# A change to a kernel

A Trainium2 kernel in raw Bass. Each change is traced through the code before it is run; then its result is given, and at the end why.

## The inputs

The reference program's inputs, by name, type and shape:

~~~text
L0_attn_a_u: float32 [16, 256, 128]
L0_attn_a_A_log: float32 [64]
L0_attn_a_D: float32 [128]
L0_attn_a_C_re: float32 [128, 64]
L0_attn_a_C_im: float32 [128, 64]
L0_attn_a_log_dt: float32 [128]
L0_attn_b_W_attn: float32 [768, 128]
L0_attn_b_W_proj: float32 [128, 512]
L0_ffn_Wg: float32 [128, 8]
L0_ffn_bg: float32 [8]
L0_ffn_W1: float32 [8, 128, 256]
L0_ffn_b1: float32 [8, 256]
L0_ffn_W2: float32 [8, 256, 128]
L0_ffn_b2: float32 [8, 128]
~~~

## The kernel

This version passes the check below. Parts that the changes do not touch are left out, as marked.

~~~python
import math
from contextlib import ExitStack
from dataclasses import dataclass
import numpy as np
import concourse.bass as bass
from concourse import mybir
F32 = mybir.dt.float32
F16 = mybir.dt.float16
U32 = mybir.dt.uint32
I32 = mybir.dt.int32
ALU = mybir.AluOpType
ACT = mybir.ActivationFunctionType
AX_X = mybir.AxisListType.X
P = 128
BATCH, SEQ, D = 16, 256, 128
HALVES = SEQ // P
TILES = BATCH * HALVES
STATES = 64
EXPERTS, HIDDEN = 8, 256
HBLK = HIDDEN // P
HEADS, SETS = 16, 4
HD = D // HEADS
EPS = 1e-5
FREQ = 2 * SEQ
BANK = 512
CONV_BATCHES = 4
CONV_CHUNKS = BATCH // CONV_BATCHES
CONV_TILES = CONV_BATCHES * HALVES
FFN_TILES = 4
FFN_CHUNKS = TILES // FFN_TILES
CH = FFN_TILES * P
QUADS, LANES = 4, 4
# ... lines 33 to 40 stand in the diff
W_MIN, W_MAX, B1_MAX = 2.0 ** -3, 2.0 ** 7, 2.0 ** 13
PRODUCTS = ((0, 0), (0, 1), (1, 0))
# ... lines 43 to 49 stand in the diff
    f = np.arange(SEQ)
    ang = 2.0 * np.pi * np.outer(f, n) / FREQ
# ... lines 52 to 66 left out
def shape_constants():
# ... lines 68 to 70 left out
    keep = np.where(k <= q, 1.0, 0.0).astype(np.float32)
    return {
# ... lines 73 to 75 left out
        "c_ramp": np.tile(np.arange(SEQ, dtype=np.float32), (P, 1)),
        "c_eye": np.eye(P, dtype=np.float32),
# ... lines 78 to 84 stand in the diff
    with ExitStack() as ctx:
        build_in(nc, dr, out, ctx)
def build_in(nc, dr, out, ctx):
    def sb(name, shape, dt=F32, of=ctx):
        return of.enter_context(nc.sbuf_tensor(name, shape, dt))
    def sem(name):
        return ctx.enter_context(nc.semaphore(name))
    psum = ctx.enter_context(nc.psum_tensor("psum", [P, 8 * BANK], F32))
    def bank(n):
# ... lines 94 to 100 stand in the diff
    extent = sb("extent", [P, 4])
# ... lines 102 to 108 left out
    minus_half = sb("minus_half", [P, TILES])
# ... lines 110 to 116 stand in the diff
    w1 = sb("w1_parts", [P, 2, EXPERTS, HIDDEN], F16)
    b1 = sb("b1", [P, EXPERTS * HBLK])
    w2 = sb("w2_parts", [P, 2, EXPERTS * HBLK, D], F16)
    b2 = sb("b2", [EXPERTS, D])
    wqkv = sb("wqkv", [P, (SETS + 2) * D])
    wqkv_parts = sb("wqkv_parts", [P, 2, SETS + 2, D], F16)
    wproj = sb("wproj", [P, SETS, D])
    xt, xt_parts = sb("xt", [P, 2, CH]), sb("xt_parts", [P, 2, 2, CH], F16)
    logits, top = sb("logits", [P, 2, FFN_TILES, EXPERTS]), sb("top", [P, 2, FFN_TILES, 8])
# ... lines 126 to 129 left out
    comb_t = sb("comb_t", [EXPERTS, 2, CH])
    with ExitStack() as own:
# ... lines 132 to 143 left out
        khat = sb("khat", [P, 5, D], of=own)
        prod = sb("prod", [P, 2, 4, BANK], of=own)
# ... lines 146 to 164 stand in the diff
        hidden_parts_second = sb("hidden_parts_second", [P, HRING, 2, HBLK, CH], F16, of=own)
# ... lines 166 to 169 left out
    with ExitStack() as own:
# ... lines 171 to 181 left out
        o_h = sb("gen_out", [P, SETS * HALVES, HD], of=own)
# ... lines 183 to 189 stand in the diff
    do = nc.dram_tensor("gen_o", [BH, SETS, SEQ, HD], F32, kind="Internal").ap()
    x_tiles = dr["L0_attn_a_u"].rearrange("b (h p) m -> p (b h) m", p=P)
# ... lines 192 to 194 left out
    s_small, s_forward, s_dft, s_w1, s_w2, s_expw, s_attw = (sem(n) for n in (
        "landed_small", "landed_forward", "landed_dft", "landed_w1", "landed_w2", "landed_expert_rows",
# ... lines 197 to 203 stand in the diff
        agg: object
# ... lines 205 to 207 left out
    def new_norm(tag):
        return Norm(*(sem(f"{tag}_{n}") for n in ("bn_stats", "bn_aggr", "var_eps", "rstd", "normed")))
# ... lines 210 to 213 left out
    ktap_copied, khat_up, khat_copied = sem("ktap_copied"), sem("khat_up"), sem("khat_copied")
    scaled, qkv_scaled, high_cut, low_cut = (sem(n) for n in ("weights_scaled", "qkv_scaled", "high_cut", "low_cut"))
    transformed, multiplied, combined, inverted, conv_out = (sem(n) for n in (
        "transformed", "multiplied", "combined", "inverted", "conv_out"))
    xt_up, xt_copied, xt_high, xt_low, logit_up, routed, gap_exp = (sem(n) for n in (
        "xt_up", "xt_copied", "xt_high", "xt_low", "logits_up", "routed", "gap_exp"))
    combt_up, combt_copied, base_up, based = (sem(n) for n in ("comb_t_up", "comb_t_copied", "base_up", "based"))
# ... lines 221 to 234 stand in the diff
    g_pe, g_act, g_dve, g_dma = (sem(n) for n in ("gen_tensor", "gen_scalar", "gen_vector", "gen_dma"))
    l_in, l_p, l_v, l_t, l_a, l_out = (sem(n) for n in (
# ... lines 237 to 249 left out
    second = Experts(FFN_CHUNKS, False, stream, mixed, hidden_second, hidden_parts_second, w1, w2)
# ... lines 251 to 279 left out
    def sync_loads(e):
# ... lines 281 to 296 left out
        e.dma_start(inverse[:], dr["c_inverse"]).then_inc(s_dft, 16)
        load_x(2)
        load_x(3)
        e.dma_start(wg[:], dr["L0_ffn_Wg"]).then_inc(s_expw, 16)
        e.dma_start(bg[:], dr["L0_ffn_bg"].rearrange("(a n) -> a n", a=1).to_broadcast([P, EXPERTS]))\
         .then_inc(s_expw, 16)
        e.dma_start(expert_no[:], dr["c_expert"]).then_inc(s_expw, 16)
# ... lines 304 to 310 stand in the diff
        for ch in range(CONV_CHUNKS):
            tiles = slice(ch * CONV_TILES, (ch + 1) * CONV_TILES)
            e.wait_ge(conv_out, HALVES * (ch + 1))
            e.dma_start(kept_x[:, tiles], stream[:, tiles]).then_inc(s_kept, 16)
    FORWARD_AT = (26, 34, 42, 50)
    def scalar_taps(e):
        e.wait_ge(s_small, SMALL)
# ... lines 318 to 397 left out
        for i, (flat, (high, _)) in enumerate(CUTS):
# ... lines 399 to 404 left out
        for i, (flat, (high, low)) in enumerate(CUTS):
# ... lines 406 to 453 left out
    def vector_residual(e, ch):
        for h in range(HALVES):
# ... lines 456 to 461 stand in the diff
        gpsimd_norm_rstd(e, expert_norm, m.at + ch, ch * FFN_TILES, FFN_TILES)
    def vector_route_normed(e, m, ch):
        vector_norm_out(e, expert_norm, m.at + ch, m.x, ch * FFN_TILES, FFN_TILES)
    def tensor_xt(e, m, ch):
        n = m.at + ch
        e.wait_ge(expert_norm.out, n + 1)
        if n:
            e.wait_ge(combt_copied, n)
        for i in range(FFN_TILES):
            last = e.transpose(bank(6)[:, i * P:(i + 1) * P], normed[:, ch * FFN_TILES + i, :], eye[:])
        last.then_inc(xt_up, 1)
    def scalar_xt(e, m, ch):
# ... lines 474 to 478 left out
        if not m.whole:
            e.copy(xt_parts[:, s, 0, :], bank(6)).then_inc(xt_high, 1)
    def gpsimd_xt_low(e, m, ch):
        s = ch % 2
        e.wait_ge(xt_high, m.at + ch + 1)
        e.tensor_tensor(xt_parts[:, s, 1, :], xt[:, s, :], xt_parts[:, s, 0, :], ALU.subtract).then_inc(xt_low, 1)
# ... lines 485 to 500 stand in the diff
        for i in range(FFN_TILES):
            last = e.max(top[:, s, i, :], logits[:, s, i, :])
        last.then_inc(routed, 1)
        e.wait_ge(routed, STEPS * n + 2)
        for i in range(FFN_TILES):
            last = e.max_index(top_at[:, s, i, :], top[:, s, i, :], logits[:, s, i, :])
        last.then_inc(routed, 1)
        e.tensor_tensor(gap[:, s, :], top[:, s, :, 1], top[:, s, :, 0], ALU.subtract).then_inc(routed, 1)
# ... lines 509 to 512 left out
    def vector_combine(e, m, ch):
        n, s = m.at + ch, ch % 2
        at = STEPS * n
# ... lines 516 to 539 left out
    def tensor_comb_t(e, m, ch):
        n, s = m.at + ch, ch % 2
        e.wait_ge(routed, STEPS * n + 11)
        e.wait_ge(xt_copied, n + 1)
        if not m.whole:
            e.wait_ge(xt_high, n + 1)
        for i in range(FFN_TILES):
            last = e.transpose(bank(6)[0:EXPERTS, i * P:(i + 1) * P], comb[:, s, i, :], eye[:])
        last.then_inc(combt_up, 1)
    def scalar_comb_t(e, m, ch):
# ... lines 550 to 553 left out
        e.copy(comb_t[:, s, :], bank(6)[0:EXPERTS, :]).then_inc(combt_copied, 1)
    def tensor_base(e, m, ch):
        n, s = m.at + ch, ch % 2
# ... lines 557 to 569 stand in the diff
        if ex == 0 and not m.whole:
            e.wait_ge(xt_high, m.at + ch + 1)
            e.wait_ge(xt_low, m.at + ch + 1)
        for k in range(HBLK):
# ... lines 574 to 576 left out
            cols = slice(k * P, (k + 1) * P)
# ... lines 578 to 587 left out
        scale = 1.0 if m.whole else 1.0 / WSCALE
# ... lines 589 to 612 left out
        r, to = i % HRING, bank(4 + i % 2)
# ... lines 614 to 629 left out
        s, i, t0 = ch % 2, (m.at + ch) * EXPERTS + ex, ch * FFN_TILES
# ... lines 631 to 644 left out
    def vector_mixed_stats(e, ch, after):
        e.wait_ge(accum, after)
        vector_norm_stats(e, mixed_norm, ch, mixed, ch * FFN_TILES, FFN_TILES)
    def vector_mixed_normed(e, ch):
        vector_norm_out(e, mixed_norm, ch, mixed, ch * FFN_TILES, FFN_TILES)
# ... lines 650 to 687 left out
    def tensor_at_x(e, b):
# ... lines 689 to 696 stand in the diff
    def scalar_at_x(e, b):
        e.wait_ge(at_up, b + 1)
        if b >= 2:
            e.wait_ge(v_up, b - 1)
        e.copy(at_x[:, b % 2, 0, :], bank(at_bank(b))[:, 0:SEQ]).then_inc(at_high, 1)
    def vector_at_x(e, b):
        e.wait_ge(at_high, b + 1)
# ... lines 704 to 771 stand in the diff
                                wqkv_parts[:, w_part, SETS + 1, :], start=(i == 0), stop=(i == len(PRODUCTS) - 1))
        last.then_inc(v_up, 1)
# ... lines 774 to 886 stand in the diff
        tiles = slice(HALVES * b, HALVES * (b + 1))
# ... lines 888 to 907 stand in the diff
        e.tensor_tensor(bad[:], bad_scores[:], bad_weights[:], ALU.max).then_inc(judged, 1)
# ... lines 909 to 912 left out
        for ch in range(CONV_CHUNKS):
# ... lines 914 to 931 left out
        for ch in range(CONV_CHUNKS):
# ... lines 933 to 941 left out
        for ch in range(CONV_CHUNKS):
# ... lines 943 to 985 left out
    def tensor_first(e):
        e.wait_ge(low_cut, CONV_CHUNKS)
        e.wait_ge(s_attw, ATTW)
        for ch in range(FFN_CHUNKS):
            for ex in range(EXPERTS):
# ... lines 991 to 1010 left out
                if ch == FFN_CHUNKS - 2:
                    if ex == 2:
                        tensor_at_x(e, 0)
                    elif ex in (3, 4, 5):
# ... lines 1015 to 1020 stand in the diff
        e.wait_ge(s_expw, EXPW)
        e.wait_ge(conv_out, HALVES * CONV_CHUNKS)
        e.wait_ge(low_cut, CONV_CHUNKS)
        for ch in range(FFN_CHUNKS):
            for ex in range(EXPERTS):
# ... lines 1026 to 1032 left out
                if ch == FFN_CHUNKS - 2:
                    if ex == 2:
                        scalar_at_x(e, 0)
                    elif ex in (3, 4, 5):
# ... lines 1037 to 1042 stand in the diff
        for ch in range(FFN_CHUNKS):
            for ex in range(EXPERTS):
# ... lines 1045 to 1060 left out
                if ch == FFN_CHUNKS - 2:
                    if ex == 2:
# ... lines 1063 to 1077 stand in the diff
                if ch + 1 < FFN_CHUNKS:
                    gpsimd_route(e, first, ch + 1, ex)
# ... lines 1080 to 1093 stand in the diff
                if (ch, ex) == (0, 2):
                    tensor_count(e)
# ... lines 1096 to 1102 stand in the diff
            for ex in range(EXPERTS):
                scalar_relu(e, second, ch, ex)
# ... lines 1105 to 1107 left out
        for ch in range(FFN_CHUNKS):
# ... lines 1109 to 1120 left out
    def gpsimd_second(e):
        for ch in range(FFN_CHUNKS):
            for ex in range(EXPERTS):
                gpsimd_low(e, second, ch, ex)
                if ch + 1 < FFN_CHUNKS:
                    gpsimd_route(e, second, ch + 1, ex)
    def sync_store(e, m, ch, stored_of):
# ... lines 1128 to 1265 stand in the diff
    def tensor_general_experts(e, m, weights_landed):
        e.wait_ge(g_weights, weights_landed)
        for ch in range(FFN_CHUNKS):
# ... lines 1269 to 1276 left out
        for ch in range(FFN_CHUNKS):
# ... lines 1278 to 1283 left out
        for ch in range(FFN_CHUNKS):
# ... lines 1285 to 1296 left out
        for ch in range(FFN_CHUNKS):
# ... lines 1298 to 1341 left out
        for ch in range(FFN_CHUNKS):
# ... lines 1343 to 1466 left out
        for ch in range(FFN_CHUNKS):
# ... lines 1468 to 1518 left out
    dr = {k: nc.dram_tensor(k, a.shape, mybir.dt.from_np(a.dtype), kind="ExternalInput").ap()
          for k, a in arrays.items()}
# ... lines 1521 to 1524 left out
~~~

## The check

Each version is built for the chip and then run in the instruction-level simulator with its race detector on. The run must end, and the outputs must be finite and agree with the reference within bounds. A version can fail by a data race, a semaphore race, a deadlock, NaN or inf, wrong values, a read of memory that it has not written, or a refusal by the build. The simulator fills memory that was never written with NaN and refuses most reads of bytes that still belong to an earlier tile.

## Change 1, to the kernel above

~~~diff
--- before.py
+++ after.py
@@ -33,8 +33,13 @@
 SLOT = 32
 SCALE = 1.0 / math.sqrt(HD)
 PAIRS = SETS // 2
-UNIT = 3 * 2 * P
+TILE = 3 * BANK
 GROUPS = QUADS * PAIRS
+STEPS_B = 2 * GROUPS
+TURNS = GROUPS // 2
+PROBS = 6
+WEIGH_LAG = 4
+KEYS, SWAPPED = SETS, SETS + 1
 RDEN_MIN, RDEN_MAX = 1e-15, 1e25
 MASKED = -1e38
 WSCALE = 64.0
@@ -43,7 +48,6 @@
 HRING = 4
 LAG = 2
 ERING = 8
-SHARES = ((320, 2 * SEQ), (160, 320), (0, 160))
 ROWS = 2 * LANES * HD
 def dft_constants():
     n = np.arange(SEQ)
@@ -78,7 +82,6 @@
         "c_keep": np.concatenate([keep, keep], axis=1),
         "c_masked": np.stack([np.where(np.arange(SEQ)[None, :] <= k + P * h, 0.0, MASKED) for h in range(HALVES)],
                              axis=1).astype(np.float32),
-        "c_lanes": (np.arange(P)[:, None] // HD % LANES == np.arange(LANES)[None, :]).astype(np.float32),
         "c_expert": np.tile(np.arange(EXPERTS, dtype=np.float32), (P, FFN_TILES, 1)),
     }
 def build(nc, dr, out):
@@ -94,7 +97,7 @@
         return psum[:, n * BANK:(n + 1) * BANK]
     stream = sb("stream", [P, TILES, D])
     mixed = sb("mixed", [P, TILES, D])
-    good = sb("good", [P, BATCH + 1])
+    good = sb("good", [P, 2])
     bad = sb("bad", [1, 1], I32)
     bad_weights, bad_scores = sb("bad_weights", [1, 1]), sb("bad_scores", [1, 1])
     widest = sb("widest", [P, 2 * EXPERTS])
@@ -110,7 +113,7 @@
     eye = sb("eye", [P, P])
     ramp = sb("ramp", [P, SEQ])
     keep = sb("keep", [P, 2 * P])
-    lanes = sb("lanes", [P, LANES])
+    in_bounds = sb("in_bounds", [P, P])
     expert_no = sb("expert_no", [P, FFN_TILES, EXPERTS])
     wg = sb("wg", [P, EXPERTS])
     bg = sb("bg", [P, EXPERTS])
@@ -146,19 +149,17 @@
         yhat = sb("yhat", [P, 2, 4, BANK], of=own)
     with ExitStack() as own:
         at_x = sb("at_x", [P, 2, 2, SEQ], F16, of=own)
-        parts = sb("parts", [P, 2, 2, SETS + 1, SEQ], F16, of=own)
-        qstack = sb("qstack", [P, 2, QUADS, SETS + 1, SEQ], F16, of=own)
-        kfull = sb("kfull", [P, 2, QUADS, SEQ], F16, of=own)
-        kstack = sb("kstack", [P, 2, LANES, QUADS, SEQ], F16, of=own)
+        parts = sb("parts", [P, 2, 2, SETS + 2, SEQ], F16, of=own)
+        qstack = sb("qstack", [P, 2, QUADS, SETS, SEQ], F16, of=own)
+        kstack = sb("kstack", [P, 2, QUADS, SEQ], F16, of=own)
         vstack = sb("vstack", [P, 2, HALVES, HEADS, SLOT], of=own)
         with ExitStack() as inner:
             hidden_first = sb("hidden_first", [P, HRING, HBLK, CH], of=inner)
             hidden_parts_first = sb("hidden_parts_first", [P, HRING, 2, HBLK, CH], F16, of=inner)
-        prob = sb("prob", [P, 3, LANES, UNIT], of=own)
+        prob = sb("prob", [P, PROBS, TILE], of=own)
         o_tok = sb("o_tok", [P, 2, BANK], of=own)
-        o_norm = sb("o_norm", [P, 2, PAIRS, 2 * 2 * LANES, SLOT], of=own)
-        rden = sb("rden", [P, 2, GROUPS, 2 * 2 * LANES], of=own)
-        in_range = sb("in_range", [P, GROUPS * 2 * 2 * LANES], of=own)
+        o_norm = sb("o_norm", [P, PAIRS, 2 * 2 * LANES, SLOT], of=own)
+        rden = sb("rden", [P, TURNS, 2 * 2 * LANES, 2], of=own)
         o_rows = sb("o_rows", [P, PAIRS, HALVES, 2, P], of=own)
     with ExitStack() as own:
         hidden_second = sb("hidden_second", [P, HRING, HBLK, CH], of=own)
@@ -183,7 +184,7 @@
         gen_tok, gen_rows = sb("gen_out_tokens", [P, SETS * D], of=own), sb("gen_out_rows", [P, SETS * P], of=own)
     BH = BATCH * HEADS
     kept_x = nc.dram_tensor("kept_x", [P, TILES, D], F32, kind="Internal").ap()
-    scratch = nc.dram_tensor("qk_parts", [2, ROWS, QUADS, SETS + 1, SEQ], F16, kind="Internal").ap()
+    scratch = nc.dram_tensor("qk_parts", [2, ROWS, QUADS, SETS + 2, SEQ], F16, kind="Internal").ap()
     dq = nc.dram_tensor("gen_q", [BH, SETS, HD, SEQ], F32, kind="Internal").ap()
     dk = nc.dram_tensor("gen_k", [BH, HD, SEQ], F32, kind="Internal").ap()
     dv = nc.dram_tensor("gen_v_rows", [BH, SEQ, HD], F32, kind="Internal").ap()
@@ -197,7 +198,7 @@
         "landed_attn_weights"))
     s_x = [sem(f"landed_x{i}") for i in range(CONV_CHUNKS)]
     s_kept, s_stored = sem("kept_x_stored"), sem("out_stored")
-    SMALL, DFT, EXPW, ATTW = 6 * 16, 2 * 16, 5 * 16, 4 * 16
+    SMALL, DFT, EXPW, ATTW = 6 * 16, 2 * 16, 5 * 16, 3 * 16
     @dataclass
     class Norm:
         stats: object
@@ -221,14 +222,15 @@
     hid_up, relued, low_first, low_second, down_up, accum = (sem(n) for n in (
         "hidden_up", "relued", "low_first_half", "low_second_half", "down_up", "accumulated"))
     STEPS = 12
+    STACK = 2 * 2 * LANES * 16
     ranged, range_up, counted, count_up, judged = (sem(n) for n in (
         "weight_ranged", "weight_range_up", "counted", "count_up", "judged"))
     zeroed, at_up, at_high, at_low, qkv_up, hi_done, lo_done, v_up, v_copied = (sem(n) for n in (
         "v_zeroed", "at_x_up", "at_x_high", "at_x_low", "qkv_up", "qk_high", "qk_low", "v_up", "v_copied"))
     s_parts = [sem(f"parts_stored{i}") for i in range(2)]
     s_stack = [sem(f"stack_landed{i}") for i in range(2)]
-    k_spread, scored, exped, masked_pool, masked_dve, weighed = (sem(n) for n in (
-        "k_spread", "scored", "exped", "masked_on_gpsimd", "masked_on_vector", "weighed"))
+    third_free, scored, exped, masked_pool, masked_dve, weighed = (sem(n) for n in (
+        "third_bank_free", "scored", "exped", "masked_on_gpsimd", "masked_on_vector", "weighed"))
     turned, inverted_den, o_normed, rows_up, in_count, projected, attn_done = (sem(n) for n in (
         "out_turned", "den_inverted", "out_normed", "rows_turned", "range_counted", "projected", "attn_done"))
     g_stream, g_weights = sem("gen_stream_landed"), sem("gen_weights_landed")
@@ -304,7 +306,6 @@
         e.dma_start(b1[:], dr["b1_cols"]).then_inc(s_expw, 16)
         e.dma_start(b2[:], dr["L0_ffn_b2"]).then_inc(s_expw, 16)
         e.dma_start(keep[:], dr["c_keep"]).then_inc(s_attw, 16)
-        e.dma_start(lanes[:], dr["c_lanes"]).then_inc(s_attw, 16)
         e.dma_start(wqkv[:], dr["w_attn_cols"]).then_inc(s_attw, 16)
         e.dma_start(wproj[:], dr["w_proj_rows"]).then_inc(s_attw, 16)
     def sync_keep(e):
@@ -456,6 +457,8 @@
             e.wait_ge(inverted, HALVES * ch + h + 1)
             half = stream[:, ch * CONV_TILES:(ch + 1) * CONV_TILES, :].rearrange("p (b h) m -> p h b m", h=HALVES)[:, h]
             e.tensor_tensor(half, bank(4 + h).rearrange("p (b m) -> p b m", m=D), half, ALU.add).then_inc(conv_out, 1)
+    def bias_bank(m, ch):
+        return bank(6) if m is second and ch == 0 else bank(7)
     def vector_route_stats(e, m, ch):
         vector_norm_stats(e, expert_norm, m.at + ch, m.x, ch * FFN_TILES, FFN_TILES)
     def gpsimd_route_rstd(e, m, ch):
@@ -485,16 +488,18 @@
     def tensor_logits(e, m, ch):
         n, s = m.at + ch, ch % 2
         e.wait_ge(xt_copied, n + 1)
+        if m is second and ch == 0:
+            e.wait_ge(xt_high, n + 1)
         if n:
             e.wait_ge(based, n)
         for i in range(FFN_TILES):
-            last = e.matmul(bank(7)[:, i * EXPERTS:(i + 1) * EXPERTS], xt[:, s, i * P:(i + 1) * P], wg[:], start=True,
+            last = e.matmul(bias_bank(m, ch)[:, i * EXPERTS:(i + 1) * EXPERTS], xt[:, s, i * P:(i + 1) * P], wg[:], start=True,
                             stop=True)
         last.then_inc(logit_up, 1)
     def vector_top(e, m, ch):
         n, s = m.at + ch, ch % 2
         e.wait_ge(logit_up, n + 1)
-        e.tensor_tensor(logits[:, s], bank(7)[:, 0:FFN_TILES * EXPERTS].rearrange("p (t e) -> p t e", e=EXPERTS),
+        e.tensor_tensor(logits[:, s], bias_bank(m, ch)[:, 0:FFN_TILES * EXPERTS].rearrange("p (t e) -> p t e", e=EXPERTS),
                         bg[:].rearrange("p (a e) -> p a e", a=1).to_broadcast([P, FFN_TILES, EXPERTS]), ALU.add)\
          .then_inc(routed, 1)
         e.wait_ge(routed, STEPS * n + 1)
@@ -557,13 +562,14 @@
         e.wait_ge(combt_copied, n + 1)
         e.wait_ge(routed, STEPS * n + 1)
         for i in range(FFN_TILES):
-            last = e.matmul(bank(7)[:, i * P:(i + 1) * P], comb_t[:, s, i * P:(i + 1) * P], b2[:], start=True, stop=True)
+            last = e.matmul(bias_bank(m, ch)[:, i * P:(i + 1) * P], comb_t[:, s, i * P:(i + 1) * P], b2[:], start=True,
+                            stop=True)
         last.then_inc(base_up, 1)
     def vector_base(e, m, ch):
         n, t0 = m.at + ch, ch * FFN_TILES
         e.wait_ge(base_up, n + 1)
         e.wait_ge(routed, STEPS * n + 12)
-        e.tensor_tensor(m.y[:, t0:t0 + FFN_TILES, :], bank(7).rearrange("p (t m) -> p t m", m=D),
+        e.tensor_tensor(m.y[:, t0:t0 + FFN_TILES, :], bias_bank(m, ch).rearrange("p (t m) -> p t m", m=D),
                         m.x[:, t0:t0 + FFN_TILES, :], ALU.add).then_inc(based, 1)
     def tensor_up(e, m, ch, ex):
         s, i = ch % 2, (m.at + ch) * EXPERTS + ex
@@ -689,8 +695,10 @@
         e.wait_ge(mixed_norm.out, HALVES * b // FFN_TILES + 1)
         if b == 0:
             e.wait_ge(based, FFN_CHUNKS - 1)
+        elif b == 2:
+            e.wait_ge(lo_done, 6)
         else:
-            e.wait_ge(v_copied, b)
+            e.wait_ge(v_copied, max(1, b - 1))
         for h in range(HALVES):
             last = e.transpose(bank(at_bank(b))[:, h * P:(h + 1) * P], normed[:, HALVES * b + h, :], eye[:])
         last.then_inc(at_up, 1)
@@ -704,68 +712,73 @@
         e.tensor_tensor(at_x[:, b % 2, 1, :], bank(at_bank(b))[:, 0:SEQ], at_x[:, b % 2, 0, :], ALU.subtract)\
          .then_inc(at_low, 1)
     def qkv_bank(b, j):
-        return (6, 7, 6)[j] if b == 0 else (7, 6, 7)[j]
+        return (6, 7, 6)[j] if b == 0 else 6
     def qkv_sets(j):
         return range(2 * j, min(2 * j + 2, SETS + 1))
     def tensor_qk(e, b, j):
         e.wait_ge(at_low, b + 1)
-        if j == 0 and b == 0:
+        if b == 0 and j == 0:
             e.wait_ge(xt_high, FFN_CHUNKS)
-        elif j == 0 and b == 1:
-            e.wait_ge(based, FFN_CHUNKS)
-        elif j == 0 and b == 2:
-            e.wait_ge(lo_done, 6)
-        elif j == 0:
+        elif b == 0 and j == 1:
+            e.wait_ge(routed, STEPS * (FFN_CHUNKS - 1) + 1)
+        elif b == 0:
+            e.wait_ge(lo_done, 1)
+        elif j == 1 and b >= 3:
             e.wait_ge(attn_done, b - 2)
-        elif j == 1 and b == 0:
-            e.wait_ge(routed, STEPS * (FFN_CHUNKS - 1) + 1)
-        elif j == 2:
-            e.wait_ge(lo_done, 3 * b + 1)
+        elif j:
+            e.wait_ge(lo_done, 3 * b + j)
         to = bank(qkv_bank(b, j))
         for n, g in enumerate(qkv_sets(j)):
             for i, (w_part, x_part) in enumerate(PRODUCTS):
                 last = e.matmul(to[:, n * SEQ:(n + 1) * SEQ], wqkv_parts[:, w_part, g, :], at_x[:, b % 2, x_part, :],
                                 start=(i == 0), stop=(i == len(PRODUCTS) - 1))
         last.then_inc(qkv_up, 1)
+    def qk_places(b, j, part):
+        if j < 2:
+            return parts[:, b % 2, part, 2 * j:2 * j + 2, :]
+        blocks = parts[:, b % 2].rearrange("p h g t -> p (h g) t")
+        at = (KEYS, SETS + 2 + SWAPPED) if part == 0 else (SWAPPED, SETS + 2 + KEYS)
+        return blocks[:, at[0]:at[1] + 1:at[1] - at[0], :]
+    def qk_source(b, j):
+        if j < 2:
+            return bank(qkv_bank(b, j)).rearrange("p (g t) -> p g t", t=SEQ)
+        return bank(qkv_bank(b, j))[:, 0:SEQ].rearrange("p (a t) -> p a t", a=1).to_broadcast([P, 2, SEQ])
     def scalar_qk(e, b, j):
-        g = qkv_sets(j)
         e.wait_ge(qkv_up, 3 * b + j + 1)
         if b >= 2 and j == 0:
             e.wait_ge(s_parts[b % 2], 64 * (b // 2))
-        src = bank(qkv_bank(b, j))[:, 0:len(g) * SEQ].rearrange("p (g t) -> p g t", t=SEQ)
-        e.mul(parts[:, b % 2, 0, g[0]:g[-1] + 1, :], src, 1.0 / WSCALE).then_inc(hi_done, 1)
+        e.mul(qk_places(b, j, 0), qk_source(b, j), 1.0 / WSCALE).then_inc(hi_done, 1)
     def vector_qk(e, b, j):
-        g = qkv_sets(j)
         e.wait_ge(hi_done, 3 * b + j + 1)
-        src = bank(qkv_bank(b, j))[:, 0:len(g) * SEQ].rearrange("p (g t) -> p g t", t=SEQ)
-        e.scalar_tensor_tensor(out=parts[:, b % 2, 1, g[0]:g[-1] + 1, :], in0=src, scalar=1.0 / WSCALE,
-                               in1=parts[:, b % 2, 0, g[0]:g[-1] + 1, :], op0=ALU.mult, op1=ALU.subtract)\
-         .then_inc(lo_done, 1)
+        high = qk_places(b, j, 0) if j < 2 else parts[:, b % 2, 0, KEYS:KEYS + 1, :].to_broadcast([P, 2, SEQ])
+        e.scalar_tensor_tensor(out=qk_places(b, j, 1), in0=qk_source(b, j), scalar=1.0 / WSCALE, in1=high, op0=ALU.mult,
+                               op1=ALU.subtract).then_inc(lo_done, 1)
     def sync_stack(e, b):
         s = b % 2
         e.wait_ge(lo_done, 3 * (b + 1))
         if b >= 2:
-            e.wait_ge(s_stack[s], 64 * (b // 2))
+            e.wait_ge(s_stack[s], STACK * (b // 2))
         for c in range(QUADS):
-            e.dma_start(scratch[s].rearrange("(a r) c g t -> r a c (g t)", a=2)[:, :, c],
-                        parts[c * SLOT:(c + 1) * SLOT, s].rearrange("r a g t -> r a (g t)")).then_inc(s_parts[s], 16)
+            e.dma_start(scratch[s].rearrange("(p h) c g t -> p h c (g t)", h=2)[:, :, c],
+                        parts[c * SLOT:(c + 1) * SLOT, s].rearrange("p h g t -> p h (g t)")).then_inc(s_parts[s], 16)
         e.wait_ge(s_parts[s], 64 * (b // 2 + 1))
         if b >= 2:
-            e.wait_ge(scored, LANES * GROUPS * (b - 1))
-            e.wait_ge(k_spread, b - 1)
-        twice = scratch[s:s + 1].rearrange("a r c g t -> a r (c g t)").to_broadcast([2, ROWS, QUADS * (SETS + 1) * SEQ])
-        e.dma_start(qstack[:, s].rearrange("p c g t -> p (c g t)"), twice).then_inc(s_stack[s], 16)
-        krows = scratch[s][:, :, SETS, :]
-        half = ROWS // 2
-        e.dma_start(kfull[0:ROWS, s], krows).then_inc(s_stack[s], 16)
-        e.dma_start(kfull[ROWS:ROWS + half, s], krows[half:ROWS]).then_inc(s_stack[s], 16)
-        e.dma_start(kfull[ROWS + half:P, s], krows[0:half]).then_inc(s_stack[s], 16)
+            e.wait_ge(scored, STEPS_B * (b - 1))
+        for lane in range(LANES):
+            rows = scratch[s, 2 * HD * lane:2 * HD * (lane + 1)]
+            for twice in range(2):
+                at = slice(SLOT * lane + 2 * HD * twice, SLOT * lane + 2 * HD * (twice + 1))
+                e.dma_start(qstack[at, s].rearrange("p c g t -> p c (g t)"),
+                            rows[:, :, 0:SETS, :].rearrange("p c g t -> p c (g t)")).then_inc(s_stack[s], 16)
+                e.dma_start(kstack[at, s], rows[:, :, KEYS + twice, :]).then_inc(s_stack[s], 16)
     def tensor_v(e, b):
         s = b % 2
         if b == 0:
             e.wait_ge(combt_copied, FFN_CHUNKS)
+        elif b + 1 < BATCH:
+            e.wait_ge(lo_done, 3 * (b + 2))
         else:
-            e.wait_ge(lo_done, 3 * b + 2)
+            e.wait_ge(attn_done, BATCH - 2)
         for h in range(HALVES):
             for i, (w_part, x_part) in enumerate(PRODUCTS):
                 last = e.matmul(bank(6)[:, h * P:(h + 1) * P], at_x[:, s, x_part, h * P:(h + 1) * P],
@@ -774,113 +787,125 @@
     def scalar_v(e, b):
         e.wait_ge(v_up, b + 1)
         if b == 0:
-            e.wait_ge(zeroed, 2)
+            e.wait_ge(zeroed, 3)
         if b >= 2:
             e.wait_ge(weighed, GROUPS * (b - 1))
-        e.mul(vstack[:, b % 2, :, :, 0:HD].rearrange("p h n d -> p (h n) d"),
-              bank(6)[:, 0:HALVES * D].rearrange("p (n d) -> p n d", d=HD), 1.0 / WSCALE).then_inc(v_copied, 1)
-    def vector_spread_k(e, b):
-        s = b % 2
-        e.wait_ge(s_stack[s], 64 * (b // 2 + 1))
-        if b >= 2:
-            e.wait_ge(scored, LANES * GROUPS * (b - 1))
+        slots = vstack[:, b % 2].rearrange("p h (o i l) r -> p (h o) i l r", i=2, l=LANES)
+        values = bank(6)[:, 0:HALVES * D].rearrange("p (o i l d) -> p o i l d", i=2, l=LANES, d=HD)
+        for i in range(2):
+            last = e.mul(slots[:, :, i, :, 2 * HD * i:2 * HD * i + HD], values[:, :, i], 1.0 / WSCALE)
+        last.then_inc(v_copied, 1)
+    def step_of(n):
+        b, g, half = n // STEPS_B, n // 2 % GROUPS, n % 2
+        return b, g, 2 * (g // 4) + g % 2, g // 2 % 2, half
+    def tensor_scores(e, n):
+        b, g, c, pair, half = step_of(n)
+        s, to = b % 2, psum[:, TILE * (n % 2):TILE * (n % 2 + 1)]
+        if n >= 2:
+            e.wait_ge(exped, n - 1)
+        else:
+            e.wait_ge(relued, HBLK * EXPERTS * FFN_CHUNKS)
+            e.wait_ge(accum, EXPERTS * FFN_CHUNKS)
+        if n % STEPS_B == 0:
+            e.wait_ge(s_stack[s], STACK * (b // 2 + 1))
+        def operands(j):
+            at = slice(SLOT * (2 * half + j), SLOT * (2 * half + j + 1))
+            return kstack[at, s, c], qstack[at, s, c, 2 * pair:2 * pair + 2, :]
+        def first_keys(j):
+            k, q = operands(j)
+            return e.matmul(to[:, j * BANK:(j + 1) * BANK], k[:, 0:P], q.rearrange("p g (h q) -> p h g q", q=P),
+                            start=True, stop=True)
+        def second_keys(j):
+            k, q = operands(j)
+            return e.matmul(to[:, 2 * BANK + j * SEQ:2 * BANK + (j + 1) * SEQ], k[:, P:SEQ], q[:, :, P:SEQ], start=True,
+                            stop=True)
+        second_keys(0).then_inc(third_free, 1)
+        first_keys(1)
+        first_keys(0)
+        e.wait_ge(third_free, n + 1)
+        second_keys(1).then_inc(scored, 1)
+    def scalar_exp(e, n):
+        if n >= PROBS:
+            e.wait_ge(weighed, (n - PROBS) // 2 + 1)
+        e.wait_ge(scored, n + 1)
+        e.activation(prob[:, n % PROBS, :], psum[:, TILE * (n % 2):TILE * (n % 2 + 1)], ACT.Exp, scale=SCALE)\
+         .then_inc(exped, 1)
+    def diagonal(n):
+        return prob[:, n % PROBS, :].rearrange("p (n q) -> p n q", q=2 * P)[:, 0:5:2, :]
+    def kept(n):
+        return keep[:].rearrange("p (a q) -> p a q", a=1).to_broadcast([P, n, 2 * P])
+    def gpsimd_mask(e, gi):
+        e.wait_ge(exped, 2 * gi + 1)
+        e.tensor_tensor(diagonal(2 * gi), diagonal(2 * gi), kept(3), ALU.mult).then_inc(masked_pool, 1)
+    def vector_mask(e, gi):
+        e.wait_ge(exped, 2 * gi + 2)
+        e.tensor_tensor(diagonal(2 * gi + 1), diagonal(2 * gi + 1), kept(3), ALU.mult).then_inc(masked_dve, 1)
+        sixth = prob[:, 2 * gi % PROBS:2 * gi % PROBS + 2, TILE - 2 * P:TILE]
+        e.tensor_tensor(sixth, sixth, kept(2), ALU.mult).then_inc(masked_dve, 1)
+    def tensor_weigh(e, n):
+        gi, keys = divmod(n, 2)
+        b, g, c, _, _ = step_of(n)
+        to = bank(7)
+        if keys == 0:
+            if g == 0:
+                e.wait_ge(v_copied, b + 1)
+            if gi == 0:
+                e.wait_ge(based, FFN_CHUNKS)
+            elif gi % 2 == 0:
+                e.wait_ge(turned, gi // 2)
+            e.wait_ge(masked_pool, gi + 1)
+        e.wait_ge(masked_dve, n + 1)
         for lane in range(LANES):
-            last = e.tensor_scalar(kstack[:, s, lane].rearrange("p c t -> p (c t)"),
-                                   kfull[:, s].rearrange("p c t -> p (c t)"), lanes[:, lane:lane + 1], None, ALU.mult)
-        last.then_inc(k_spread, 1)
-    def tensor_scores(e, b, grp, lane):
-        c, pair = divmod(grp, PAIRS)
-        s, u = b % 2, (b * GROUPS + grp) * LANES + lane
-        sbk = psum[:, 2 * (u % 2) * BANK:2 * (u % 2) * BANK + UNIT]
-        qs = qstack[:, s, c, 2 * pair:2 * pair + 2, :]
-        if u < 2:
-            e.wait_ge(relued, HBLK * EXPERTS * FFN_CHUNKS)
-        else:
-            e.wait_ge(exped, u - 1)
-        if grp == 0 and lane == 0:
-            e.wait_ge(s_stack[s], 64 * (b // 2 + 1))
-            e.wait_ge(k_spread, b + 1)
-        e.matmul(sbk[:, 0:2 * SEQ], kstack[:, s, lane, c, 0:P], qs.rearrange("p g (h q) -> p h g q", q=P), start=True,
-                 stop=True)
-        e.matmul(sbk[:, 2 * SEQ:UNIT], kstack[:, s, lane, c, P:SEQ], qs[:, :, P:SEQ], start=True, stop=True)\
-         .then_inc(scored, 1)
-    def scalar_exp(e, b, grp, lane):
-        gi = b * GROUPS + grp
-        u = gi * LANES + lane
-        if lane == 0 and gi >= 3:
-            e.wait_ge(weighed, gi - 2)
-        e.wait_ge(scored, u + 1)
-        e.activation(prob[:, gi % 3, lane, :], psum[:, 2 * (u % 2) * BANK:2 * (u % 2) * BANK + UNIT], ACT.Exp,
-                     scale=SCALE).then_inc(exped, 1)
-    def mask(e, b, grp, lane):
-        gi = b * GROUPS + grp
-        diag = prob[:, gi % 3, lane, :].rearrange("p (n q) -> p n q", q=2 * P)[:, 0:3:2, :]
-        e.wait_ge(exped, gi * LANES + lane + 1)
-        return e.tensor_tensor(diag, diag, keep[:].rearrange("p (a q) -> p a q", a=1).to_broadcast([P, 2, 2 * P]),
-                               ALU.mult)
-    def gpsimd_mask(e, b, grp, lane):
-        mask(e, b, grp, lane).then_inc(masked_pool, 1)
-    def vector_mask(e, b, grp, lane):
-        mask(e, b, grp, lane).then_inc(masked_dve, 1)
-    def tensor_weigh(e, b, grp, part):
-        c = grp // PAIRS
-        gi = b * GROUPS + grp
-        to = bank(4 + gi % 2)
-        last_part = part == len(SHARES)
-        cols = slice(SEQ, 2 * SEQ) if last_part else slice(*SHARES[part])
-        keys, ins = (1, slice(2 * SEQ, UNIT)) if last_part else (0, cols)
-        if part == 0:
-            if grp == 0:
-                e.wait_ge(v_copied, b + 1)
-            if gi < 2:
-                e.wait_ge(accum, EXPERTS * FFN_CHUNKS)
-            else:
-                e.wait_ge(turned, gi - 1)
-            e.wait_ge(exped, LANES * (gi + 1))
-        if part == 1:
-            e.wait_ge(masked_pool, 2 * (gi + 1))
-            e.wait_ge(masked_dve, 2 * (gi + 1))
-        for lane in range(LANES):
-            last = e.matmul(to[SLOT * lane:SLOT * (lane + 1), cols], vstack[:, b % 2, keys, c * LANES + lane, :],
-                            prob[:, gi % 3, lane, ins], start=(part == 0), stop=last_part)
-        if last_part:
+            p = prob[:, (2 * gi + lane // 2) % PROBS, :]
+            j = lane % 2
+            out_, ins = ((to, p[:, j * BANK:(j + 1) * BANK]) if keys == 0 else
+                         (to[:, SEQ:2 * SEQ], p[:, 2 * BANK + j * SEQ:2 * BANK + (j + 1) * SEQ]))
+            last = e.matmul(out_[SLOT * lane:SLOT * (lane + 1)], vstack[:, b % 2, keys, c * LANES + lane, :], ins,
+                            start=(keys == 0 and gi % 2 == 0), stop=(keys == 1 and gi % 2 == 1))
+        if keys == 1:
             last.then_inc(weighed, 1)
-    def vector_turn(e, b, grp):
-        gi = b * GROUPS + grp
-        s, r = b % 2, grp % 2
-        c, pair = divmod(grp, PAIRS)
-        e.wait_ge(weighed, gi + 1)
-        e.transpose(o_tok[:, r, :], bank(4 + gi % 2)).then_inc(turned, 1)
-        heads = o_tok[:, r, :].rearrange("p (n r) -> p n r", r=SLOT)
-        rd = rden[:, s, grp, :].rearrange("p (n a) -> p n a", a=1)
-        e.wait_ge(turned, gi + 1)
-        e.reciprocal(rd, heads[:, :, HD:HD + 1]).then_inc(inverted_den, 1)
-        e.wait_ge(inverted_den, gi + 1)
-        e.tensor_tensor(o_norm[:, s, pair, :, c * HD:(c + 1) * HD], heads[:, :, 0:HD],
-                        rd.to_broadcast([P, 2 * 2 * LANES, HD]), ALU.mult).then_inc(o_normed, 1)
+    def vector_turn(e, t):
+        b, _, c, pair, _ = step_of(4 * t)
+        o, r, at = c // 2, t % 2, t % TURNS
+        e.wait_ge(weighed, 2 * t + 2)
+        e.transpose(o_tok[:, r, :], bank(7)).then_inc(turned, 1)
+        heads = o_tok[:, r, :].rearrange("p (n i r) -> p n i r", i=2, r=2 * HD)
+        e.wait_ge(turned, t + 1)
+        e.reciprocal(rden[:, at], heads[:, :, :, HD]).then_inc(inverted_den, 1)
+        e.wait_ge(inverted_den, t + 1)
+        e.tensor_tensor(o_norm[:, pair, :, 2 * HD * o:2 * HD * (o + 1)].rearrange("p n (i d) -> p n i d", i=2),
+                        heads[:, :, :, 0:HD],
+                        rden[:, at].rearrange("p n (i a) -> p n i a", a=1).to_broadcast([P, 2 * 2 * LANES, 2, HD]),
+                        ALU.mult).then_inc(o_normed, 1)
     def vector_rows(e, b):
-        s = b % 2
-        e.wait_ge(o_normed, GROUPS * (b + 1))
+        e.wait_ge(o_normed, TURNS * (b + 1))
         if b:
             e.wait_ge(projected, b)
-        e.transpose(o_rows[:].rearrange("p a h k t -> p (a h k t)"), o_norm[:, s].rearrange("p a n r -> p (a n r)"))\
+        e.transpose(o_rows[:].rearrange("p a h k t -> p (a h k t)"), o_norm[:].rearrange("p a n r -> p (a n r)"))\
          .then_inc(rows_up, 1)
-        rd = rden[:, s].rearrange("p g n -> p (g n)")
-        e.tensor_scalar(in_range[:], rd, RDEN_MIN, None, ALU.is_ge).then_inc(in_count, 1)
+        rd = rden[:].rearrange("p g n i -> p (g n i)")
+        if b == 0:
+            e.wait_ge(zeroed, 3)
+        else:
+            e.wait_ge(in_count, 2 * b)
+        e.scalar_tensor_tensor(out=in_bounds[:], in0=rd, scalar=RDEN_MIN, in1=in_bounds[:], op0=ALU.is_ge, op1=ALU.mult)\
+         .then_inc(in_count, 1)
         e.wait_ge(in_count, 2 * b + 1)
-        e.scalar_tensor_tensor(out=in_range[:], in0=rd, scalar=RDEN_MAX, in1=in_range[:], op0=ALU.is_le, op1=ALU.mult,
-                               accum_out=good[:, b:b + 1]).then_inc(in_count, 1)
+        e.scalar_tensor_tensor(out=in_bounds[:], in0=rd, scalar=RDEN_MAX, in1=in_bounds[:], op0=ALU.is_le, op1=ALU.mult)\
+         .then_inc(in_count, 1)
     def tensor_project(e, b):
         e.wait_ge(rows_up, b + 1)
-        if b < BATCH - 2:
-            e.wait_ge(lo_done, 3 * (b + 2) + 3)
-        elif b == BATCH - 2:
-            e.wait_ge(attn_done, b)
+        if b + 3 < BATCH:
+            e.wait_ge(lo_done, 3 * (b + 3) + 1)
+        elif b + 3 == BATCH:
+            e.wait_ge(v_copied, BATCH - 1)
+        elif b + 2 == BATCH:
+            e.wait_ge(routed, STEPS * FFN_CHUNKS + 1)
         else:
             e.wait_ge(based, FFN_CHUNKS + 1)
         for h in range(HALVES):
             for g in range(SETS):
-                last = e.matmul(bank(7)[:, h * P:(h + 1) * P], o_rows[:, g // 2, h, g % 2, :], wproj[:, g, :],
+                last = e.matmul(bank(6)[:, h * P:(h + 1) * P], o_rows[:, g // 2, h, g % 2, :], wproj[:, g, :],
                                 start=(g == 0), stop=(g == SETS - 1))
         last.then_inc(projected, 1)
     def vector_attended(e, b):
@@ -888,20 +913,20 @@
         e.wait_ge(projected, b + 1)
         if b == 0:
             e.wait_ge(s_kept, 16 * CONV_CHUNKS)
-        e.tensor_tensor(stream[:, tiles, :], bank(7)[:, 0:SEQ].rearrange("p (h m) -> p h m", h=HALVES),
+        e.tensor_tensor(stream[:, tiles, :], bank(6)[:, 0:SEQ].rearrange("p (h m) -> p h m", h=HALVES),
                         mixed[:, tiles, :], ALU.add).then_inc(attn_done, 1)
     def vector_count(e):
         e.wait_ge(in_count, 2 * BATCH)
-        e.reduce_sum(good[:, BATCH:BATCH + 1], good[:, 0:BATCH], AX_X).then_inc(counted, 1)
+        e.reduce_sum(good[:, 1:2], in_bounds[:], AX_X).then_inc(counted, 1)
         e.wait_ge(count_up, 1)
         e.reduce_sum(good[0:1, 0:1], bank(7)[0:1, 0:P], AX_X).then_inc(counted, 1)
     def tensor_count(e):
         e.wait_ge(attn_done, BATCH)
         e.wait_ge(counted, 1)
-        e.transpose(bank(7)[0:1, 0:P], good[:, BATCH:BATCH + 1], eye[:]).then_inc(count_up, 1)
+        e.transpose(bank(7)[0:1, 0:P], good[:, 1:2], eye[:]).then_inc(count_up, 1)
     def vector_judge(e):
         e.wait_ge(counted, 2)
-        e.tensor_scalar(bad_scores[:], good[0:1, 0:1], float(BATCH * SEQ * HEADS * SETS) - 0.5, None, ALU.is_lt)\
+        e.tensor_scalar(bad_scores[:], good[0:1, 0:1], float(P * P) - 0.5, None, ALU.is_lt)\
          .then_inc(judged, 1)
         e.wait_ge(ranged, EXPERTS + 6)
         e.wait_ge(judged, 1)
@@ -1015,6 +1040,11 @@
                         tensor_qk(e, 0, ex - 3)
                     elif ex == 7:
                         tensor_v(e, 0)
+                if ch == FFN_CHUNKS - 1:
+                    if ex == 2:
+                        tensor_at_x(e, 1)
+                    elif ex in (3, 4, 5):
+                        tensor_qk(e, 1, ex - 3)
         for due in TAIL:
             tensor_down(e, first, *due)
     def scalar_first(e):
@@ -1037,6 +1067,11 @@
                         scalar_qk(e, 0, ex - 3)
                     elif ex == 7:
                         scalar_v(e, 0)
+                if ch == FFN_CHUNKS - 1:
+                    if ex == 2:
+                        scalar_at_x(e, 1)
+                    elif ex in (3, 4, 5):
+                        scalar_qk(e, 1, ex - 3)
     def vector_first(e):
         e.wait_ge(low_cut, CONV_CHUNKS)
         e.wait_ge(s_attw, ATTW)
@@ -1063,15 +1098,22 @@
                         vector_at_x(e, 0)
                     elif ex in (3, 4, 5):
                         vector_qk(e, 0, ex - 3)
-                if (ch, ex) == (FFN_CHUNKS - 1, 6):
-                    vector_spread_k(e, 0)
+                if ch == FFN_CHUNKS - 1:
+                    if ex == 2:
+                        vector_at_x(e, 1)
+                    elif ex in (3, 4, 5):
+                        vector_qk(e, 1, ex - 3)
         for due in TAIL:
             vector_accumulate(e, first, *due)
     def gpsimd_first(e):
         e.wait_ge(conv_out, HALVES * CONV_CHUNKS)
         e.memset(vstack[:], 0.0).then_inc(zeroed, 1)
         e.wait_ge(zeroed, 1)
-        e.memset(vstack[:, :, :, :, HD:HD + 1], 1.0).then_inc(zeroed, 1)
+        ones = vstack[:].rearrange("p s h (o i l) r -> p (s h o) i l r", i=2, l=LANES)
+        for i in range(2):
+            last = e.memset(ones[:, :, i, :, 2 * HD * i + HD:2 * HD * i + HD + 1], 1.0)
+        last.then_inc(zeroed, 1)
+        e.memset(in_bounds[:], 1.0).then_inc(zeroed, 1)
         for ch in range(FFN_CHUNKS):
             for ex in range(EXPERTS):
                 gpsimd_low(e, first, ch, ex)
@@ -1080,14 +1122,15 @@
                 if ch and ex == 1:
                     gpsimd_mixed_rstd(e, ch - 1)
     def tensor_second(e):
-        e.wait_ge(exped, BATCH * GROUPS * LANES)
-        e.wait_ge(turned, BATCH * GROUPS)
+        e.wait_ge(exped, LAST)
         for ch in range(FFN_CHUNKS):
             for ex in range(EXPERTS):
                 tensor_up(e, second, ch, ex)
                 if due := lagging(ch, ex):
                     tensor_down(e, second, *due)
                 if ch + 1 < FFN_CHUNKS:
+                    if (ch + 1, ex) == (1, 2):
+                        e.wait_ge(attn_done, BATCH)
                     if (ch + 1, ex) == (1, 3):
                         e.wait_ge(counted, 2)
                     tensor_route(e, second, ch + 1, ex)
@@ -1096,7 +1139,7 @@
         for due in TAIL:
             tensor_down(e, second, *due)
     def scalar_second(e):
-        e.wait_ge(scored, BATCH * GROUPS * LANES)
+        e.wait_ge(scored, LAST)
         e.wait_ge(weighed, BATCH * GROUPS)
         e.wait_ge(attn_done, BATCH)
         for ch in range(FFN_CHUNKS):
@@ -1128,138 +1171,104 @@
         t0 = ch * FFN_TILES
         e.wait_ge(accum, EXPERTS * (m.at + ch + 1))
         e.dma_start(out_tiles[:, t0:t0 + FFN_TILES, :], mixed[:, t0:t0 + FFN_TILES, :]).then_inc(stored_of, 16)
-    ATT_STEPS = [divmod(n, GROUPS) for n in range(BATCH * GROUPS)]
-    LAST = BATCH * GROUPS
-    def att_step(n):
-        return [ATT_STEPS[i] if 0 <= i < LAST else None for i in (n, n - 1, n - 2)]
+    LAST = BATCH * STEPS_B
+    STARTS = [divmod(n, STEPS_B) for n in range(LAST)]
+    def tensor_beside(e, b, at):
+        if b + 2 < BATCH and at == 0:
+            tensor_at_x(e, b + 2)
+        if b + 2 < BATCH and at in (4, 8, 12):
+            tensor_qk(e, b + 2, at // 4 - 1)
+        if b and at == 6:
+            tensor_project(e, b - 1)
+        if b + 1 < BATCH and at == 14:
+            tensor_v(e, b + 1)
+        if b + 1 == BATCH:
+            if at == 0:
+                e.wait_ge(v_copied, BATCH)
+                tensor_xt(e, second, 0)
+            elif at == 4:
+                tensor_logits(e, second, 0)
+            elif at == 10:
+                e.wait_ge(attn_done, BATCH - 1)
+                tensor_comb_t(e, second, 0)
+            elif at == 14:
+                tensor_base(e, second, 0)
     def tensor_attention(e):
-        for n in range(LAST + 2):
-            now, back, older = att_step(n)
-            if now:
-                tensor_scores(e, *now, 0)
-            if older:
-                tensor_weigh(e, *older, len(SHARES))
-            if now and now[0] + 1 < BATCH:
-                nxt = now[0] + 1
-                if now[1] == 0:
-                    tensor_at_x(e, nxt)
-                elif now[1] == 1:
-                    tensor_qk(e, nxt, 1)
-            elif now:
-                if now[1] == 2:
-                    tensor_xt(e, second, 0)
-                elif now[1] == 3:
-                    e.wait_ge(attn_done, BATCH - 1)
-                    tensor_logits(e, second, 0)
-                elif now[1] == 6:
-                    tensor_comb_t(e, second, 0)
-                elif now[1] == 7:
-                    tensor_base(e, second, 0)
-            if now:
-                tensor_scores(e, *now, 1)
-            if back:
-                tensor_weigh(e, *back, 0)
-            if now:
-                tensor_scores(e, *now, 2)
-            if back:
-                tensor_weigh(e, *back, 1)
-            if now and now[0] + 1 < BATCH:
-                if now[1] == 0:
-                    tensor_qk(e, nxt, 0)
-                elif now[1] == 1:
-                    tensor_qk(e, nxt, 2)
-                elif now[1] == 2:
-                    tensor_v(e, nxt)
-            if now:
-                tensor_scores(e, *now, 3)
-            if back:
-                tensor_weigh(e, *back, 2)
-            if now and now[1] == 2 and now[0]:
-                tensor_project(e, now[0] - 1)
+        for n in range(LAST + WEIGH_LAG):
+            if n < LAST:
+                tensor_scores(e, n)
+                tensor_beside(e, *STARTS[n])
+            if n >= WEIGH_LAG:
+                tensor_weigh(e, n - WEIGH_LAG)
         tensor_project(e, BATCH - 1)
     def scalar_attention(e):
         e.wait_ge(down_up, EXPERTS * FFN_CHUNKS)
         for n in range(LAST):
-            now, _, _ = att_step(n)
-            nxt = now[0] + 1
-            scalar_exp(e, *now, 0)
-            if nxt < BATCH:
-                if now[1] == 0:
-                    scalar_at_x(e, nxt)
-                elif now[1] == 1:
-                    scalar_qk(e, nxt, 1)
-            else:
-                if now[1] == 2:
+            b, at = STARTS[n]
+            scalar_exp(e, n)
+            if b + 2 < BATCH and at == 0:
+                scalar_at_x(e, b + 2)
+            if b + 2 < BATCH and at in (4, 8, 12):
+                scalar_qk(e, b + 2, at // 4 - 1)
+            if b + 1 < BATCH and at == 14:
+                scalar_v(e, b + 1)
+            if b + 1 == BATCH:
+                if at == 0:
                     scalar_xt(e, second, 0)
-                elif now[1] == 3:
+                elif at == 6:
                     scalar_gap(e, second, 0)
-                elif now[1] == 6:
+                elif at == 11:
                     scalar_comb_t(e, second, 0)
-            scalar_exp(e, *now, 1)
-            scalar_exp(e, *now, 2)
-            if nxt < BATCH:
-                if now[1] == 0:
-                    scalar_qk(e, nxt, 0)
-                elif now[1] == 1:
-                    scalar_qk(e, nxt, 2)
-                elif now[1] == 2:
-                    scalar_v(e, nxt)
-            scalar_exp(e, *now, 3)
+    def vector_beside(e, b, at):
+        if b + 2 < BATCH and at == 0:
+            vector_at_x(e, b + 2)
+        if b + 2 < BATCH and at in (4, 8, 12):
+            vector_qk(e, b + 2, at // 4 - 1)
+        if b and at == 5:
+            vector_rows(e, b - 1)
+        if b and at == 7:
+            vector_attended(e, b - 1)
+        if b == 1 and at == 1:
+            vector_mixed_stats(e, FFN_CHUNKS - 1, EXPERTS * FFN_CHUNKS)
+        if b == 1 and at == 13:
+            vector_mixed_normed(e, FFN_CHUNKS - 1)
+        if b + 1 == BATCH:
+            if at == 0:
+                vector_top(e, second, 0)
+            elif at == 8:
+                vector_combine(e, second, 0)
+            elif at == 15:
+                vector_base(e, second, 0)
     def vector_attention(e):
-        for n in range(LAST + 2):
-            now, _, older = att_step(n)
-            if now == (1, 0):
-                vector_mixed_stats(e, FFN_CHUNKS - 1, EXPERTS * FFN_CHUNKS)
-            if now == (2, 0):
-                vector_mixed_normed(e, FFN_CHUNKS - 1)
-            if older:
-                vector_turn(e, *older)
-            if now and now[0] + 1 < BATCH:
-                nxt = now[0] + 1
-                if now[1] == 0:
-                    vector_at_x(e, nxt)
-                elif now[1] == 1:
-                    vector_qk(e, nxt, 1)
-                elif now[1] == 6:
-                    vector_spread_k(e, nxt)
-            elif now:
-                if now[1] == 0:
-                    e.wait_ge(attn_done, FFN_TILES // HALVES)
-                    vector_route_stats(e, second, 0)
-                elif now[1] == 1:
-                    vector_route_normed(e, second, 0)
-                elif now[1] == 3:
-                    vector_top(e, second, 0)
-                elif now[1] == 4:
-                    vector_combine(e, second, 0)
-                elif now[1] == 7:
-                    vector_base(e, second, 0)
-            if now:
-                vector_mask(e, *now, 2)
-            if now and now[0] + 1 < BATCH:
-                if now[1] == 0:
-                    vector_qk(e, nxt, 0)
-                elif now[1] == 1:
-                    vector_qk(e, nxt, 2)
-            if now:
-                vector_mask(e, *now, 3)
-            if now and now[0] and now[1] == 1:
-                vector_rows(e, now[0] - 1)
-            if now and now[0] and now[1] == 2:
-                vector_attended(e, now[0] - 1)
+        for n in range(LAST):
+            b, at = STARTS[n]
+            if (b, at) == (BATCH - 2, 8):
+                e.wait_ge(attn_done, FFN_TILES // HALVES)
+                vector_route_stats(e, second, 0)
+            if (b, at) == (BATCH - 2, 12):
+                vector_route_normed(e, second, 0)
+            if n % 4 == 3 and n >= WEIGH_LAG + 3:
+                vector_turn(e, n // 4 - 1)
+            if not (b + 1 == BATCH and at == 0):
+                vector_beside(e, b, at)
+            if (b, at) == (BATCH - 1, 5):
+                vector_beside(e, b, 0)
+            if n % 2:
+                vector_mask(e, n // 2)
+        vector_turn(e, LAST // 4 - 1)
         vector_rows(e, BATCH - 1)
         vector_attended(e, BATCH - 1)
     def gpsimd_attention(e):
         for n in range(LAST):
-            now, _, _ = att_step(n)
-            if now == (1, 0):
+            b, at = STARTS[n]
+            if (b, at) == (1, 8):
                 gpsimd_mixed_rstd(e, FFN_CHUNKS - 1)
-            gpsimd_mask(e, *now, 0)
-            if now == (BATCH - 1, 0):
+            if (b, at) == (BATCH - 2, 10):
                 gpsimd_route_rstd(e, second, 0)
-            if now == (BATCH - 1, 2):
+            if (b, at) == (BATCH - 1, 4):
                 gpsimd_xt_low(e, second, 0)
-            gpsimd_mask(e, *now, 1)
+            if n % 2 == 0:
+                gpsimd_mask(e, n // 2)
     MAIN = 2 * FFN_CHUNKS * EXPERTS
     GEN = 3 * FFN_CHUNKS * EXPERTS
     WROTE = 16 * (SETS + 1 + HALVES)
~~~

### Trace

1. Hunks in order.
 - Constants: TILE=1536, STEPS_B=16, TURNS=4, PROBS=6, WEIGH_LAG=4, KEYS=4, SWAPPED=5. UNIT, SHARES and c_lanes go.
 - Buffers: `good` [P,2]; new `in_bounds`; `parts` and scratch get 6 blocks; `qstack` 4 sets; `kfull` gone; `kstack` [P,2,QUADS,SEQ]; `prob` six tiles; `o_norm` single; `rden` [P,4,16,2].
 - Semaphores: ATTW 3*16, STACK 256, `third_free` for `k_spread`.
 - `bias_bank` puts second chunk 0 in bank 6.
 - at_x/qk/v/project waits and banks change: bank 6 for all but part of batch 0.
 - Stack DMAs, scores (banks 0-5), exp, masks, weigh (bank 7), turn, rows and count are rewritten.
 - Batch 1 preparation moves into chunk 7 of the first experts; `tensor_second` waits and the attention loops are new.

2. Space and aliases. Per partition: at_x 2048, parts 12288, qstack 16384, kstack 4096, vstack 8192, total 43008; before 61440. prob stays 36864. Everything after shrinks or stays. prob covers hidden_first and its parts (32768 bytes); exp starts after `e.wait_ge(down_up, EXPERTS * FFN_CHUNKS)`. The visible second hidden buffers take 32768 bytes over at_x, parts, qstack and half of kstack; `scalar_second` waits scored LAST and weighed. Closed for the printed allocations.

3. Key placement. Is the split product complete? For j=2, high goes to flattened blocks 4 and 11 (`4:12:7`), low to 5 and 10 (`5:11:5`). So KEYS holds hi, lo over h=0,1 and SWAPPED lo, hi. Scratch row is 2p+h; 16 rows per lane are one head's 8 dimensions times two parts. q is laid down twice, against KEYS then SWAPPED: hi·hi, lo·lo, hi·lo, lo·hi. The low op reads block 4 after hi_done, writes 5 and 10, and has one PSUM input.

4. DMAs. Stores are [32,2,1536] both sides. Loads: [16,4,1024] and [16,4,256] both sides. 4 lanes × 2 × 2 × 16 = 256 = STACK. For b=2, the store waits s_stack[0]≥256, the reload waits scored≥16, all of batch 0's steps. ATTW has keep, wqkv, wproj: 48. Counts agree.

5. Scores. Step n uses banks 0-2 or 3-5. The two `second_keys` come from different row tiles and share a bank: could they collide? The Trainium skill's PSUM page says two such TensorE writes raise a collision. `e.wait_ge(third_free, n + 1)` follows the increment on `second_keys(0)`; the `first_keys` use separate banks. Steps 0 and 1 wait relued and accum, freeing banks 0-5; n=2 waits exped≥1, n=255 waits 254. The 1536 columns are all written before exp. Closed.

6. Masks. Blocks of 256: j=0 gives 0,1; j=1 gives 2,3; second halves are 4,5. Diagonals are 0,2,4,5. `[0:5:2]` takes 0,2,4; `sixth` takes block 5 of both steps in slots 0-1, 2-3 or 4-5. Weigh keys 0 of gi waits masked_pool gi+1 and masked_dve 2gi+1; keys 1 waits 2gi+2. Exp n=6 reuses slot 0 after weighed≥1, n=7 likewise; both steps of that group have then been read.

7. Weigh and v. g=0,1,2,3 give c=0,1,0,1 and pair=0,0,1,1, so an even/odd gi pair shares the pair and differs in i. v fills columns 16i..16i+7, the one is at 16i+8, others zero. Can two groups add in bank 7 safely? Only the even keys-0 matmul starts, over all 512 columns of each lane quadrant; later ones add, and the other slots contribute zero. Nothing else writes bank 7 in the printed attention loops: qk, v, project, xt and second chunk 0 use bank 6. at_bank's definition is left out, so its bank for b≥1 rests on the waits that fit bank 6. vstack's values wait zeroed≥3; reuse for b=2 waits weighed≥8.

8. Turn. t=0 waits weighed≥2; weigh gi=2 waits turned≥1. The transposed 512 columns form 16×2×16; denominator at 8; reciprocal output [P,16,2] matches. o_norm gets 16o+8i, the old c*8. Single o_norm and rden: rows(b-1) sits at at=5, the first turn of b at at=7, last turn of b-1 at at=3. The turn waits for its own `turned` before overwriting rden and o_norm, later on the FIFO VectorE than the reads. RAW waits o_normed 4(b+1).

9. in_bounds is memset by GpSimd under zeroed=3, waited before the first use. rden flattens to 4*16*2=128. In-place products wait 2b, then 2b+1. Count P*P with threshold 16383.5 matches. The two ones memsets are disjoint, and each Q7 core takes its share in order.

10. Bank 6 walk. Chunk 7: at_x(1) waits v_copied≥1; qk(1,0) at_low≥2; qk(1,1) lo_done≥4; qk(1,2) lo_done≥5. Batch 0: at_x(2) waits lo_done≥6; qk(2,1) 7; qk(2,2) 8; v(1) 9. Batch 1: at_x(3) v_copied≥2; qk(3,0); project(0) lo_done≥10; qk(3,1) attn_done≥1, which covers lo_done 10 through project; qk(3,2) 11; v(2) 12. Batch 13: project(12) lo_done≥46. Batch 14: project(13) v_copied≥15; v(15) attn_done≥14. at_x slot reuse waits v_up≥b-1. No gap.

11. Last batch. xt waits v_copied 16; logits wait xt_copied and xt_high; project(14) waits routed≥97; comb_t attn_done≥15; base combt_copied≥9; project(15) based≥9. Does VectorE deliver? Top is at at=5, deliberately after rows(14); TensorE issued logits at 4 and waits at 6. Attended at 7 precedes combine at 8; comb_t is at 10, its copy at 11, base at 14 and read at 15. No circular wait.

12. Ordinary progress. Turn at n waits weighed through step n-4, which TensorE issues in iteration n after scores(n). That weigh needs masks from earlier iterations. exp(n) needs at most weigh step n-5, issued in iteration n-1. Rows at 5 feed project at 6, attended at 7 feeds qk at 8. No cycle. Mixed chunk 7: stats (1,1), rstd (1,8), normed (1,13); at_x(14) runs in batch 12. The route norm uses (14,8), (14,10), (14,12).

13. Second phase. Banks 0-5 are free at exped LAST. `attn_done, BATCH` guards bank 6 at (1,2); count in bank 7 waits attn_done BATCH, and counted≥2 guards the route at (1,3). Which ex routes what is left out in `tensor_route`; the guards cover both from those points.

14. Forecast: no fault stands. The riskiest access is `second_keys(1)` into the bank `second_keys(0)` has just written from another row tile; the `third_free` wait closes it. Next is bank 6's chain, closed by `e.wait_ge(attn_done, b - 2)` and its partners. What remains is in omitted lines.

Verdict before the run: it passes the check (chance of passing: 85 in 100).

### Result

The version passed the check. It also gave the right result on a Trainium2 chip.

## Why change 1 passed

A near version failed with a data race:

~~~text
PsumBankConflict: PSUM bank conflict (core 0): PE WRITE(psum) and the earlier PE WRITE(psum) both use PSUM bank 2, partitions 0-31, and nothing orders them: the earlier instruction is PE instruction #2235 and engine PE is only synchronized with PE instructions through #2234. PSUM collision: two Tensor Engine matmuls from different row tiles (stationary operands at SBUF partitions 0 and 32, tiling mode 32x128) write the same PSUM bank quadrant (partitions 0-127 and 0-127) without ordering. The PE array runs different row tiles of one tiling mode concurrently; on trn2 this is NRT error 1004 (PSUM_COLLISION) at 4 or more fp32 columns per matmul and silently wrong sums at 1-2 columns.
[cut]
~~~

From that version to this one:

~~~diff
--- before.py
+++ after.py
@@ -230,6 +230,6 @@
     s_parts = [sem(f"parts_stored{i}") for i in range(2)]
     s_stack = [sem(f"stack_landed{i}") for i in range(2)]
-    scored, exped, masked_pool, masked_dve, weighed = (sem(n) for n in (
-        "scored", "exped", "masked_on_gpsimd", "masked_on_vector", "weighed"))
+    third_free, scored, exped, masked_pool, masked_dve, weighed = (sem(n) for n in (
+        "third_bank_free", "scored", "exped", "masked_on_gpsimd", "masked_on_vector", "weighed"))
     turned, inverted_den, o_normed, rows_up, in_count, projected, attn_done = (sem(n) for n in (
         "out_turned", "den_inverted", "out_normed", "rows_turned", "range_counted", "projected", "attn_done"))
@@ -820,7 +820,8 @@
             return e.matmul(to[:, 2 * BANK + j * SEQ:2 * BANK + (j + 1) * SEQ], k[:, P:SEQ], q[:, :, P:SEQ], start=True,
                             stop=True)
-        second_keys(0)
+        second_keys(0).then_inc(third_free, 1)
         first_keys(1)
         first_keys(0)
+        e.wait_ge(third_free, n + 1)
         second_keys(1).then_inc(scored, 1)
     def scalar_exp(e, n):
~~~

The riskiest place is the shared third bank in `tensor_scores`. On even steps, `second_keys(0)` and `second_keys(1)` read stationary rows from partitions 0 and 32 and write the two 256-column halves of bank 2. On odd steps the rows start at 64 and 96 and the bank is 5. Each output covers all four quadrants. Disjoint columns do not help: the Trainium skill's PSUM page says TensorE writes from different row tiles into one bank and quadrant collide, and that software must order them.

The near version issued `second_keys(0)`, `first_keys(1)`, `first_keys(0)`, `second_keys(1)` with no wait. Its message gives bank 2, stationary partitions 0 and 32, and earlier instruction #2235, with PE synchronized only through #2234. That fits the even-step pair, with #2235 being `second_keys(0)`; the two first-key writes go to banks 1 and 0, so issue order alone bought nothing.

The passing version attaches `.then_inc(third_free, 1)` to `second_keys(0)` and places `e.wait_ge(third_free, n + 1)` before `second_keys(1)`. There is one increment per step, so the count meets exactly step n's write. The first-key matmuls sit between the two, in separate banks. The chip run of the passing version was right; the near version on a chip is not run.

The trace in hindsight. Step 5 decided it: it names the two row tiles, the shared bank and the wait that orders them, which is the very conflict the near version hit. The sums recount: 43008 against 61440 bytes, STACK 256, `lo_done` 10 and 46, `routed` 97. Step 2's space reuse, step 7's bank for `at_bank` and step 13's `tensor_route` rested on left-out lines. The checker pass settles those for that run, including the accumulation of two groups in bank 7, and the chip's right result agrees.

To carry over. When a rewrite puts outputs of K=32 matmuls from different row tiles of one tiling mode into one PSUM bank and quadrant, even at disjoint columns, find what orders the second after the first, such as the semaphore increment on the first matmul and the wait before the second, or an explicit drain; TensorE issue order does not replace it.
